# A change to a kernel

A Trainium2 kernel in Tile. Each change is traced through the code before it is run; then its result is given, and at the end why.

## The inputs

From the reference program:

~~~python
kernel_name = 'mk_conv_attn_hybrid_d2_conv_nchw128_f0ea8f'
~~~

The reference program's inputs, by name, type and shape:

~~~text
x: float32 [4, 128, 64, 64]
L0_conv_w_off: float32 [18, 128, 3, 3]
L0_conv_b_off: float32 [18]
L0_conv_w_mask: float32 [9, 128, 3, 3]
L0_conv_b_mask: float32 [9]
L0_conv_weight: float32 [128, 128, 3, 3]
L0_conv_bias: float32 [128]
L1_attn_rx_theta: float32 [8]
L1_attn_ry_theta: float32 [8]
L1_attn_w_comb: float32 [128, 128]
L1_attn_b_comb: float32 [128]
L1_attn_w1: float32 [512, 8]
L1_attn_b1: float32 [512]
L1_attn_w2: float32 [128, 512]
L1_attn_b2: float32 [128]
L1_attn_g1: float32 [128]
L1_attn_beta1: float32 [128]
L1_attn_g2: float32 [128]
L1_attn_beta2: float32 [128]
L1_ffn_router_w: float32 [128, 8]
L1_ffn_router_b: float32 [8]
L1_ffn_expert_w: float32 [8, 128, 128]
L1_ffn_expert_b: float32 [8, 128]
~~~

## The kernel

This version passes the check below. Parts that the changes do not touch are left out, as marked.

~~~python
import math
from contextlib import ExitStack
import concourse.bass as bass
import concourse.tile as tile
from concourse import mybir
from concourse.masks import make_identity
from concourse._compat import with_exitstack
F32 = mybir.dt.float32
I32 = mybir.dt.int32
F32R = mybir.dt.float32r
AF = mybir.ActivationFunctionType
ALU = mybir.AluOpType
AX = mybir.AxisListType
PE = mybir.EngineType.PE
DVE = mybir.EngineType.DVE
SP = mybir.EngineType.SP
POOL = mybir.EngineType.Pool
PSUM = bass.MemoryType.PSUM
DRAM = bass.MemoryType.DRAM
P = 128
C = 128
HH = 64
WW = 64
NPOS = HH * WW
NBLK = NPOS // P
CH = 512
NCH = NPOS // CH
KK = 9
HEADS = 16
HD = 8
NGRP = 4
FFN = 512
NE = 8
TW = WW + 3
LO = -2.0
HI = HH + 0.5
ROUND = 12582912.0
LAG = 2
SHARE = ((0, 2, 4, 6), (0, 1, 2, 3, 4, 5, 6)) * 2
NKT = 8
NP2 = 8
NV = 4
NF2 = 13
QW = 12
QG = 4 * QW
QR = HEADS * QW + 24
PI2_A = 6.28125
PI2_B = 2.0 * math.pi - PI2_A
SIN = (-0.1666666596354223, 0.00833324210801853, -0.00019822735835019672, 2.6347445557912756e-06)
class Beside:
    STEP = 1.82
    RATE = 0.44
    LATE = 0.50
    def __init__(self):
        self.now = self.credit = self.dve = self.pool = self.bank = 0.0
        self.lock = None
        self.rate = self.RATE
        self.queue = []
        self.deferred = []
    def later(self, when, emit):
        self.deferred.append((when, emit))
    def flush(self, until=None):
        while self.deferred:
            due = min(self.deferred, key=lambda d: d[0])
            if until is not None and due[0] > until:
                return
            self.deferred.remove(due)
            due[1]()
    def add(self, name, gen, rank, first=False):
        job = dict(name=name, gen=gen, rank=rank, late=not first, ready=self.now, need=None)
        if self._next(job):
            self.queue.append(job)
            self._sort()
    def _sort(self):
        self.queue.sort(key=lambda j: (j["rank"], j["late"]))
    def _next(self, job):
        job["need"] = next(job["gen"], None)
        return job["need"] is not None
    def _run(self, job):
        pe, dve, lat, hold, _ = job["need"]
        end = self.now
        if pe:
            end = self.now + 0.45 + pe
            self.credit -= pe
        if dve:
            self.dve = max(self.dve, end + (0.2 if pe else 0.0)) + dve
            end = self.dve
        if pe and hold is not None:
            self.bank = end
            self.lock = job if hold else None
        job["ready"] = end + lat if lat >= 0.0 and (pe or lat) else self.now
        self.floor = 0.0
        if not self._next(job):
            self.queue.remove(job)
        job["ready"] = max(job["ready"], self.floor)
    def _fits(self, job, backlog):
        pe, dve, lat, hold, after = job["need"]
        if max(job["ready"], after) > self.now + 0.3:
            return False
        if (dve or not pe) and self.dve - self.now > backlog:
            return False
        return not pe or hold is None or not (
            self.lock not in (None, job) or (self.lock is None and self.bank > self.now + 0.4)
        )
    def step(self, backlog):
        self.now += self.STEP
        self.flush(self.now)
        self.credit = min(self.credit + self.rate, self.RATE)
        for fills, limit in ((False, min(0.8, backlog)), (True, backlog), (False, backlog)):
            for _ in range(1 if fills else 8):
                job = next(
                    (j for j in self.queue
                     if (j["need"][0] > 0) == fills and self._fits(j, limit)), None
                )
                if job is None or (fills and self.credit - job["need"][0] < -self.LATE):
                    break
                self._run(job)
    def rank(self, name, rank):
        for j in self.queue:
            if j["name"] == name:
                j["rank"] = rank
        self._sort()
    def has(self, name):
        return any(j["name"] == name for j in self.queue)
    def force(self, name):
        job = next(j for j in self.queue if j["name"] == name)
        if self.lock not in (None, job):
            job = self.lock
        pe, dve, lat, hold, after = job["need"]
        self.now = max(self.now, job["ready"], after, self.dve - 2.0, self.bank if pe else 0.0)
        self.credit = 0.0
        self.flush(self.now)
        self._run(job)
    def gathered(self):
        self.pool = max(self.pool, self.now + 1.0) + 5.2
        return self.pool + 6.0
    def powered(self):
        self.pool = max(self.pool, self.dve + 0.2) + 1.1
        self.floor = self.pool + 0.3
    def drain(self, name=None):
        while True:
            self.flush()
            left = [j for j in self.queue if name is None or j["name"] == name]
            if not left:
                return
            job = left[0] if left[0]["need"][3] is None else self.lock or left[0]
            self._run(job)
FREE = -1.0
def need(pe=0.0, dve=0.0, lat=0.0, hold=False, after=0.0):
    return pe, dve, lat, hold, after
def ve(n, ops=1):
    return ops * (0.17 + n / 960.0)
MM256 = 0.44
MM128 = 0.23
def tr(n):
    return 0.13 + 0.115 * n
@with_exitstack
def kernel_body(
    ctx: ExitStack,
    tc: tile.TileContext,
# ... lines 161 to 179 left out
):
    nc = tc.nc
    NB = x.shape[0]
    xf = x.rearrange("b c h w -> b c (h w)")
    of = out.rearrange("b c h w -> b c (h w)")
    cpool = ctx.enter_context(tc.tile_pool(name="const", bufs=1))
    big = ctx.enter_context(tc.tile_pool(name="big", bufs=1))
    work = ctx.enter_context(tc.tile_pool(name="work", bufs=2))
    dram = ctx.enter_context(tc.tile_pool(name="table", bufs=1, space=DRAM))
    ps_s = ctx.enter_context(tc.tile_pool(name="ps_s", bufs=3, space=PSUM))
    ps_a = ctx.enter_context(tc.tile_pool(name="ps_a", bufs=1, space=PSUM))
    ps_m = ctx.enter_context(tc.tile_pool(name="ps_m", bufs=1, space=PSUM))
    beside = Beside()
    prepared = {}
    progress = {}
    featuring = []
    alone = []
    def misc(name):
        if alone:
            return ps_s.tile([P, 2, 512], F32, tag="sc", name=name)[:, 0, :]
        return ps_m.tile([P, 512], F32, tag="misc", name=name)
    def by_columns(dst, lhsT, rhs, start, stop):
        for c in range(0, P, 32):
            nc.tensor.matmul(
                dst[c : c + 32], lhsT=lhsT[:, c : c + 32], rhs=rhs, start=start, stop=stop
            )
    ident = cpool.tile([P, P], F32, name="ident")
    make_identity(nc, ident)
    expo = cpool.tile([P, 4], F32, name="expo")
    nc.vector.memset(expo, -0.5)
    def load(ap, shape, name):
        t = cpool.tile(shape, F32, name=name)
        nc.scalar.dma_start(out=t, in_=ap)
        return t
    def load_bc(ap, n, name):
        t = cpool.tile([P, n], F32, name=name)
        nc.scalar.dma_start(out=t, in_=ap.to_broadcast([P, n]))
        return t
    gm = load(gmean, [P, P], "gm")
    wom_sb = cpool.tile([P, KK, 32], F32, name="wom_sb")
    nc.vector.memset(wom_sb, 0.0)
    nc.scalar.dma_start(out=wom_sb[:, :, :27], in_=wom)
    bom_sb = cpool.tile([P, 1], F32, name="bom_sb")
    nc.vector.memset(bom_sb, 0.0)
    for c in range(4):
        nc.scalar.dma_start(out=bom_sb[32 * c : 32 * c + 27, :], in_=bom)
    grid_sb = load(grid, [P, NBLK, 18], "grid_sb")
    wconv_sb = load(wconv, [P, KK, C], "wconv_sb")
    bconv_sb = load(bconv.rearrange("o c -> c o"), [P, 1], "bconv_sb")
    rx_sb = load_bc(rx, HD, "rx_sb")
    ry_sb = load_bc(ry, HD, "ry_sb")
# ... lines 231 to 233 left out
    vec_sb = cpool.tile([P, 6, C], F32, name="vec_sb")
# ... lines 235 to 237 left out
    rw_sb = cpool.tile([P, 32], F32, name="rw_sb")
# ... lines 239 to 243 left out
    w1_4 = work.tile([32, FFN], F32, tag="f2", name="w1_4", bufs=NF2)
    for i in range(4):
        nc.scalar.dma_start(out=w1_4[HD * i : HD * (i + 1), :], in_=w1)
    is_lo = cpool.tile([32, 1], F32, name="is_lo")
    is_hi = cpool.tile([32, 1], F32, name="is_hi")
    pick = ident[:32, :32].rearrange("p (r l d) -> p l r d", l=2, d=HD)
    w1_h = work.tile([32, FFN], F32R, tag="f2", name="w1_h", bufs=NF2)
    w1_x = cpool.tile([32, FFN], F32R, name="w1_x")
    down = cpool.tile([P, NE], F32, name="down")
    for e in range(NE):
        nc.vector.memset(down[:, e : e + 1], float(NE - e))
    def cosine(dst, a, n, r, cost):
        nc.vector.tensor_scalar(n, a, 1.0 / (2.0 * math.pi), ROUND, ALU.mult, ALU.add)
        nc.vector.tensor_scalar(n, n, ROUND, None, ALU.subtract)
        yield need(dve=2 * cost)
        for part in (PI2_A, PI2_B):
            nc.vector.scalar_tensor_tensor(a, n, -part, a, ALU.mult, ALU.add)
        yield need(dve=3 * cost)
        nc.vector.tensor_scalar(n, a, -1.0, -math.pi / 2.0, ALU.mult, ALU.add)
        nc.vector.scalar_tensor_tensor(a, a, -math.pi / 2.0, n, ALU.add, ALU.max)
        yield need(dve=2 * cost)
        nc.vector.tensor_tensor(n, a, a, ALU.mult)
        nc.vector.tensor_scalar(r, n, -SIN[-1], None, ALU.mult)
        yield need(dve=(len(SIN) - 1) * cost)
        for c in SIN[-2::-1]:
            nc.vector.scalar_tensor_tensor(r, r, -c, n, ALU.add, ALU.mult)
        yield need(dve=cost)
        nc.vector.scalar_tensor_tensor(dst, r, -1.0, a, ALU.add, ALU.mult)
    def rsqrt(dst, var, eps, n, tag):
        t = work.tile([P, n], F32, tag=tag, name=tag)
        nc.vector.tensor_scalar(t, var, eps, None, ALU.add)
        beside.later(
            beside.dve, lambda: nc.gpsimd.tensor_tensor(dst, t, expo[:, :n], ALU.pow)
        )
        beside.powered()
    cry = cpool.tile([P, HD], F32, name="cry")
    cry_n = cpool.tile([P, HD], F32, name="cry_n")
    cry_r = cpool.tile([P, HD], F32, name="cry_r")
    def settle():
        nc.vector.tensor_reduce(is_hi, pick[:, 0], AX.XY, ALU.add)
        nc.vector.tensor_reduce(is_lo, pick[:, 1], AX.XY, ALU.add)
        nc.vector.tensor_copy(w1_h, w1_4)
        nc.vector.tensor_tensor(w1_4, w1_4, w1_h.bitcast(F32), ALU.subtract)
        nc.vector.tensor_scalar(w1_h, w1_h.bitcast(F32), is_hi, None, ALU.mult)
        nc.vector.scalar_tensor_tensor(w1_x, w1_4, is_lo, w1_h.bitcast(F32), ALU.mult, ALU.add)
        for _ in cosine(cry, ry_sb, cry_n, cry_r, 0.0):
            pass
    NFX = 2
    fxs = []
    for i in range(NFX):
        t = big.tile([P, 4, QR], F32, name=f"fx{i}")
        nc.gpsimd.memset(t, 0.0)
        h = t[:, :, : HEADS * QW].rearrange("p j (h d) -> p j h d", d=QW)
        nc.gpsimd.memset(h[:, :, :, HD : HD + 1], 1.0)
        fxs.append((t, h))
    NTAB = 2
    tabs = [dram.tile([TW * TW, 4 * C], F32, name=f"tab{i}") for i in range(NTAB)]
    zero = work.tile([P, 3, 4 * C], F32, tag="v", name="zero", bufs=NV)[:TW, :2]
    nc.gpsimd.memset(zero, 0.0)
    def borders(tab):
        tv = tab.rearrange("(y x) c -> y x c", x=TW)
        for s in (0, TW - 2):
            nc.sync.dma_start(out=tv[s : s + 2].rearrange("y x c -> x y c"), in_=zero)
            nc.sync.dma_start(out=tv[2 : TW - 2, s : s + 2, :], in_=zero[: TW - 4])
    def parked(shape, name, n=2):
        return [
            [dram.tile(shape, F32, name=f"{name}{i}_{c}") for c in range(NCH)] for i in range(n)
        ]
    x2d = parked([P, 4, C], "x2d", NB)
    fqd = parked([NGRP, P, 4, QG + 24], "fqd")
    kTd = parked([P * NGRP, CH], "kTd")
    qTd = parked([P * NGRP, CH], "qTd")
    xtd = parked([P, 4, C], "xtd", NB)
    rdd = parked([HEADS, HD, CH // HD], "rdd", NB)
    atd = parked([NGRP, P, CH], "atd", NB)
    etd = [
        [[dram.tile([P, 4, 4 * P], F32, name=f"etd{g}_{i}_{kt}") for kt in range(4)] for i in range(2)]
        for g in range(NGRP)
    ]
    def group_norm(b, xc, got):
        st = work.tile([P, 8, 6], F32, tag="gn_st", name=f"gn_st{b}")
        for i in range(8):
            yield need(dve=ve(512))
            nc.vector.bn_stats(st[:, i, :], xc[:, 512 * i : 512 * (i + 1)])
        yield need(dve=0.3, lat=0.3)
        mv = work.tile([P, 2], F32, tag="gn_mv", name=f"gn_mv{b}")
        nc.vector.bn_aggr(mv, st)
        yield need(pe=0.31, dve=0.4, lat=0.3)
        pm = misc(f"gn_pm{b}")
        nc.tensor.matmul(pm[:, 0:1], lhsT=gm, rhs=mv[:, 0:1], start=True, stop=True)
        mg = work.tile([P, 1], F32, tag="gn_mg", name=f"gn_mg{b}")
        nc.vector.tensor_copy(mg, pm[:, 0:1])
        d = work.tile([P, 1], F32, tag="gn_d", name=f"gn_d{b}")
        nc.vector.tensor_tensor(d, mv[:, 0:1], mg, ALU.subtract)
        nc.vector.scalar_tensor_tensor(d, d, d, mv[:, 1:2], ALU.mult, ALU.add)
        yield need(pe=0.31, dve=0.2, lat=0.2)
        pv = misc(f"gn_pv{b}")
        nc.tensor.matmul(pv[:, 0:1], lhsT=gm, rhs=d, start=True, stop=True)
        rs = work.tile([P, 1], F32, tag="gn_rs", name=f"gn_rs{b}")
        rsqrt(rs, pv[:, 0:1], 1e-5, 1, "gn_t")
        got.extend((mg, rs))
    def corner_table(b, xc, mg, rs, tab):
        tv = tab.rearrange("(y x) (k c) -> y x k c", x=TW, c=C)
        for ch in range(NBLK // 8):
# ... lines 348 to 350 left out
            tok = work.tile([P, 3, 4 * C], F32, tag="v", name=f"tok{b}_{ch}", bufs=NV)
            tok = tok.rearrange("p k (q c) -> p (k q) c", c=C)[:, :8]
            for i in range(0, 8, 4):
                yield need(pe=tr(4), dve=ve(512), lat=FREE)
                pt = misc(f"tok_ps{b}_{ch}_{i}")
                for n in range(4):
                    j = 8 * ch + i + n
                    nc.tensor.transpose(
                        pt[:, C * n : C * (n + 1)], xc[:, P * j : P * (j + 1)], ident
                    )
                nc.vector.tensor_copy(
                    tok[:, i : i + 4, :], pt.rearrange("p (i c) -> p i c", c=C)
                )
            def put(ch=ch, tok=tok):
                for par in range(2):
                    for k in range(4):
                        y0 = 16 * ch + par + 2 - k // 2
                        x0 = 2 - k % 2
                        queue = nc.scalar if b == 0 and k % 2 else nc.sync
                        queue.dma_start(
                            out=tv[y0 : y0 + 15 : 2, x0 : x0 + WW, k].rearrange("y x c -> x y c"),
                            in_=tok[WW * par : WW * (par + 1)],
                        )
            beside.later(beside.dve, put)
    def offsets(b, xn, idx, wt):
        xn3 = xn.rearrange("p (h w) -> p h w", w=WW)
        HB = NBLK // 2
        for half in range(2):
            blk = slice(HB * half, HB * (half + 1))
            def temp(name, n):
                return work.tile([P, HB, n], F32, tag="p2", name=f"{name}{b}_{half}", bufs=NP2)
            for n, k in enumerate((4, 0, 1, 2, 3, 5, 6, 7, 8)):
                for top in range(0, 8, 4):
                    last = n == KK - 1 and top == 4
                    yield need(pe=MM256, dve=ve(512) if last else 0.0, lat=0.2 if last else FREE, hold=not last)
                    if n == 0 and top == 0:
                        po = misc(f"om_ps{b}_{half}")
                        p3 = po.rearrange("p (h w) -> p h w", w=WW)
                    dy, dx = k // 3 - 1, k % 3 - 1
                    for c in range(4):
                        r0 = 32 * half + 8 * c
                        ra, rb_ = max(r0 + top, -dy), min(r0 + top + 4, HH - dy)
                        ca, cb = max(0, -dx), min(WW, WW - dx)
                        nc.tensor.matmul(
                            p3[32 * c : 32 * (c + 1), ra - r0 : rb_ - r0, ca:cb],
                            lhsT=wom_sb[:, k, :],
                            rhs=xn3[:, ra + dy : rb_ + dy, ca + dx : cb + dx],
                            start=(n == 0 and top == 0), stop=last,
                        )
            oc = work.tile([P, 512], F32, tag="p2", name=f"oc{b}_{half}", bufs=NP2)
            nc.vector.tensor_scalar(oc, po, bom_sb, None, ALU.add)
            yield need(pe=tr(4), dve=ve(432), lat=0.2)
            om = temp("om", 27)
            pt = misc(f"oc_ps{b}_{half}")
            for i in range(4):
                nc.tensor.transpose(
                    pt[:, P * i : P * (i + 1)], oc[:, P * i : P * (i + 1)], ident
                )
            nc.vector.tensor_copy(
                om.rearrange("p (c i) k -> p i c k", i=4),
                pt.rearrange("p (i c k) -> p i c k", c=4, k=32)[:, :, :, :27],
            )
            yield need(dve=ve(288, 2))
            mk = temp("mk", KK)
            nc.scalar.activation(mk, om[:, :, 18:27], AF.Exp, scale=-1.0)
            p = om[:, :, 0:18]
            nc.vector.tensor_tensor(p, p, grid_sb[:, blk, :], ALU.add)
            nc.vector.tensor_scalar(p, p, LO, HI, ALU.max, ALU.min)
            yield need(dve=ve(288, 3))
            fl, up, ix = temp("fl", 18), temp("up", 18), temp("ix", KK)
            nc.vector.tensor_scalar(fl, p, ROUND, None, ALU.add)
            nc.vector.tensor_scalar(fl, fl, ROUND, None, ALU.subtract)
            nc.vector.tensor_tensor(up, fl, p, ALU.is_gt)
            yield need(dve=ve(288, 2))
            nc.vector.tensor_tensor(fl, fl, up, ALU.subtract)
            nc.vector.tensor_tensor(p, p, fl, ALU.subtract)
            yield need(dve=ve(144, 3) + 0.6)
            def of_axis(t, a):
                return t.rearrange("p j (k a) -> p j k a", a=2)[:, :, :, a]
            nc.vector.tensor_scalar(mk, mk, 1.0, None, ALU.add)
            nc.vector.reciprocal(mk, mk)
            nc.vector.tensor_scalar(
                ix, of_axis(fl, 0), float(TW), 2.0 * TW + 2.0, ALU.mult, ALU.add
            )
            nc.vector.tensor_tensor(idx[:, blk, :], ix, of_axis(fl, 1), ALU.add)
            yield need(dve=ve(288))
            nc.vector.tensor_scalar(up, p, -1.0, 1.0, ALU.mult, ALU.add)
            for dy in range(2):
                yield need(dve=ve(144, 3), lat=0.2)
                nc.vector.tensor_tensor(ix, of_axis(p if dy else up, 0), mk, ALU.mult)
                for dx in range(2):
                    nc.vector.tensor_tensor(
                        wt[:, blk, :, 2 * dy + dx], ix, of_axis(p if dx else up, 1), ALU.mult
                    )
    def deform(b, tab, idx, wt):
        AHEAD = NV - 1
        units = [(j, kg) for j in range(NBLK) for kg in range(3)]
        def gather(j, kg):
            v = work.tile([P, 3, 4 * C], F32, tag="v", name=f"v{b}_{j}_{kg}", bufs=NV)
            for k in range(3):
                kk = 3 * kg + k
                nc.gpsimd.indirect_dma_start(
                    out=v[:, k, :], out_offset=None, in_=tab,
                    in_offset=bass.IndirectOffsetOnAxis(ap=idx[:, j, kk : kk + 1], axis=0),
                )
            return v, beside.gathered()
        def weigh(v, landed, j, kg):
            v4 = v.rearrange("p k (q c) -> p (k q) c", c=C)
            w12 = wt[:, j, 3 * kg : 3 * kg + 3, :].rearrange("p k q -> p (k q)")
            yield need(dve=ve(1536), after=landed)
            nc.vector.tensor_tensor(v4, v4, w12[:, :, None].to_broadcast([P, 12, C]), ALU.mult)
            yield need(dve=ve(768) + ve(384))
            nc.vector.tensor_tensor(v[:, :, : 2 * C], v[:, :, : 2 * C], v[:, :, 2 * C :], ALU.add)
            nc.vector.tensor_tensor(v[:, :, :C], v[:, :, :C], v[:, :, C : 2 * C], ALU.add)
        ahead = [gather(*units[n]) for n in range(AHEAD)]
        yield from weigh(*ahead[0], *units[0])
        for n, (j, kg) in enumerate(units):
            progress[b] = 0.1 + 0.9 * n / len(units)
            if n + AHEAD < len(units):
                ahead.append(gather(*units[n + AHEAD]))
            if n + 1 < len(units):
                yield from weigh(*ahead[1], *units[n + 1])
            v, _ = ahead.pop(0)
            ch, i = divmod(j, 4)
            if i == 0 and kg == 0:
                sT = big.tile([P, KK, CH], F32, tag="xs", name=f"sT{b}_{ch}")
                xr = work.tile([P, CH], F32, tag="p2", name=f"xr{b}_{ch}", bufs=NP2)
                nc.sync.dma_start(out=xr, in_=xf[b, :, CH * ch : CH * (ch + 1)])
            yield need(pe=tr(3), dve=ve(384), lat=FREE)
            pt = misc(f"sT_ps{b}_{j}_{kg}")
            for k in range(3):
                nc.tensor.transpose(pt[:, P * k : P * (k + 1)], v[:, k, :C], ident)
            nc.vector.tensor_copy(
                sT[:, 3 * kg : 3 * kg + 3, P * i : P * (i + 1)],
                pt[:, : 3 * P].rearrange("p (k c) -> p k c", c=P),
            )
            if i < 3 or kg < 2:
                continue
            for k in range(KK):
                for hf in range(2):
                    last = k == KK - 1 and hf == 1
                    yield need(pe=MM256, dve=ve(512) if last else 0.0, lat=0.2 if last else FREE, hold=not last)
                    if k == 0 and hf == 0:
                        po = misc(f"conv_ps{b}_{ch}")
                    by_columns(
                        po[:, 256 * hf : 256 * (hf + 1)], wconv_sb[:, k, :],
                        sT[:, k, 256 * hf : 256 * (hf + 1)], k == 0 and hf == 0, last,
                    )
            nc.vector.scalar_tensor_tensor(xr, po, bconv_sb, xr, ALU.add, ALU.add)
            while featuring:
                yield need(lat=1.0)
            yield need(pe=tr(4), dve=ve(512))
            pt = misc(f"x2_ps{b}_{ch}")
            for k in range(4):
                nc.tensor.transpose(pt[:, P * k : P * (k + 1)], xr[:, P * k : P * (k + 1)], ident)
            x2 = work.tile([P, 4, C], F32, tag="p2", name=f"x2_{b}_{ch}", bufs=NP2)
            nc.vector.tensor_copy(x2, pt.rearrange("p (i c) -> p i c", c=C))
            beside.later(beside.dve, lambda x2=x2, ch=ch: nc.sync.dma_start(out=x2d[b][ch], in_=x2))
            mean = work.tile([P, 4], F32, tag="lt_m", name=f"mean{b}_{ch}")
            rstd = work.tile([P, 4], F32, tag="lt_r", name=f"rstd{b}_{ch}")
            if b == 0:
                yield from features(b, ch, x2, mean, rstd)
            else:
                featuring.append(True)
                beside.add("prepare", features(b, ch, x2, mean, rstd), 0.5, True)
    def layer_norm_stats(src, mean, rstd, tag):
        mv = work.tile([P, 4, 2], F32, tag=f"{tag}_mv", name=f"{tag}_mv")
        for i in range(4):
            if i % 2 == 0:
                yield need(dve=2 * (ve(128) + 0.15))
            st = work.tile([P, 6], F32, tag=f"{tag}_st", name=f"{tag}_st", bufs=4)
            nc.vector.bn_stats(st, src[:, i, :])
            nc.vector.bn_aggr(mv[:, i, :], st)
        yield need(dve=0.2, lat=0.2)
        nc.vector.tensor_copy(mean, mv[:, :, 0])
        rsqrt(rstd, mv[:, :, 1], 1e-5, 4, f"{tag}_t")
    def normalized(dst, src, mean, rstd):
        for i in range(4):
            nc.vector.tensor_scalar(
                dst[:, i, :], src[:, i, :], mean[:, i : i + 1], rstd[:, i : i + 1],
                ALU.subtract, ALU.mult,
            )
    def features(b, ch, x2, mean, rstd):
        yield from layer_norm_stats(x2, mean, rstd, "lt")
        def temp(name, shape=(P, 4 * C), dt=F32):
            return work.tile(list(shape), dt, tag="p2", name=f"{name}{b}_{ch}", bufs=NP2)
        fx, f4 = fxs[ch % NFX]
        xt, a, n, r = temp("xt"), temp("ra"), temp("rn"), temp("rr")
        yield need(dve=ve(128, 4))
        normalized(xt.rearrange("p (i c) -> p i c", c=C), x2, mean, rstd)
        beside.later(
            beside.dve,
            lambda: nc.sync.dma_start(out=xtd[b][ch].rearrange("p i c -> p (i c)"), in_=xt),
        )
        yield need(dve=ve(512, 2))
        a8 = a.rearrange("p (h d) -> p h d", d=HD)
        x8 = xt.rearrange("p (h d) -> p h d", d=HD)
        nc.vector.tensor_tensor(a8, x8, rx_sb[:, None, :].to_broadcast([P, 64, HD]), ALU.add)
        yield from cosine(a, a, n, r, ve(512))
        c8 = a.rearrange("p (j h d) -> p j h d", j=4, d=HD)
        q8 = n.rearrange("p (j h d) -> p j h d", j=4, d=HD)
        yield need(dve=ve(64, 7))
        nc.vector.tensor_tensor(q8[:, :, :, 0], c8[:, :, :, 1], c8[:, :, :, 2], ALU.mult)
        for d in range(3, HD):
            nc.vector.tensor_tensor(q8[:, :, :, 0], q8[:, :, :, 0], c8[:, :, :, d], ALU.mult)
        yield need(dve=ve(64, 7), lat=0.2)
        nc.vector.tensor_tensor(q8[:, :, :, 1], c8[:, :, :, 0], c8[:, :, :, 1], ALU.mult)
        for d in range(2, HD):
            nc.vector.tensor_tensor(q8[:, :, :, d], q8[:, :, :, d - 1], c8[:, :, :, d], ALU.mult)
        beside.later(beside.dve, lambda: nc.gpsimd.tensor_copy(f4[:, :, :, :HD], q8))
        def put_values():
            for g in range(NGRP):
                nc.sync.dma_start(out=fqd[b % 2][ch][g], in_=fx[:, :, QG * g : QG * (g + 1) + 24])
        beside.later(beside.dve + 2.0, put_values)
        yield need(pe=tr(4), dve=ve(512, 2))
        pt = misc(f"fT_ps{b}_{ch}")
        for i in range(4):
            nc.tensor.transpose(pt[:, P * i : P * (i + 1)], n[:, P * i : P * (i + 1)], ident)
        hi, lo = temp("hiT"), temp("loT")
        nc.vector.tensor_copy(hi.bitcast(F32R), pt)
        nc.vector.tensor_tensor(lo.bitcast(F32R), pt, hi, ALU.subtract)
        def put(part, fT):
            kd = kTd[b % 2][ch].rearrange("(h l r d) n -> l r h d n", l=2, r=2, d=HD)
            qd = qTd[b % 2][ch].rearrange("(h r l d) n -> l r h d n", l=2, r=2, d=HD)
            for rep in range(2):
                nc.sync.dma_start(out=kd[part, rep], in_=fT)
                nc.sync.dma_start(out=qd[part, rep], in_=fT)
        beside.later(beside.dve - ve(512), lambda: put(0, hi))
        beside.later(beside.dve, lambda: put(1, lo))
        prepared[b, ch] = beside.dve + 7.0
        featuring.clear()
    def prepare(b):
        xs = big.tile([P, KK, CH], F32, tag="xs", name=f"xc{b}")
        xc = xs.rearrange("p k n -> p (k n)")[:, :NPOS]
        for i in range(4):
            nc.sync.dma_start(
                out=xc[:, 1024 * i : 1024 * (i + 1)], in_=xf[b, :, 1024 * i : 1024 * (i + 1)]
            )
        tab = tabs[b % NTAB]
# ... lines 590 to 592 left out
        yield need(lat=8.0)
        got = []
        yield from group_norm(b, xc, got)
        yield from corner_table(b, xc, *got, tab)
        idx = work.tile([P, NBLK, KK], I32, tag="idx", name=f"idx{b}", bufs=1)
        wt = work.tile([P, NBLK, KK, 4], F32, tag="wt", name=f"wt{b}", bufs=1)
        yield from offsets(b, xc, idx, wt)
        if b == 0:
            settle()
        yield from deform(b, tab, idx, wt)
    def bc4(v):
        return v[:, None, :].to_broadcast([P, 4, C])
    def temp2(name, shape=(P, 4, C)):
        return work.tile(list(shape), F32, tag="f2", name=name, bufs=NF2)
    def transposed(src, tag, got):
        yield need(pe=tr(4), dve=ve(512), lat=0.2)
        pt = misc(f"{tag}_ps")
        for i in range(4):
            nc.tensor.transpose(pt[:, P * i : P * (i + 1)], src[:, i, :], ident)
        t = temp2(f"{tag}T", (P, 512))
        nc.vector.tensor_copy(t, pt)
        got.append(t)
    def attention_out(b, ch, r, aT, a4):
        yield need(dve=ve(512))
        nc.vector.tensor_tensor(r, r, bc4(b_comb), ALU.add)
        yield need(dve=ve(512), lat=0.2)
        nc.vector.tensor_tensor(aT, aT, a4.rearrange("p i c -> p (i c)"), ALU.mult)
        for i in range(4):
            if i % 2 == 0:
                yield need(pe=2 * MM128, dve=ve(512) if i else 0.0, lat=0.0 if i else FREE, hold=not i)
            if i == 0:
                po = misc(f"ao_ps{b}_{ch}")
            by_columns(
                po[:, C * i : C * (i + 1)], aT[:, P * i : P * (i + 1)], wcomb_sb, True, True
            )
        nc.vector.tensor_tensor(r, r, po.rearrange("p (i c) -> p i c", c=C), ALU.add)
        m = work.tile([P, 4], F32, tag="ln_m", name=f"m1{b}_{ch}")
        rs = work.tile([P, 4], F32, tag="ln_r", name=f"r1{b}_{ch}")
        yield from layer_norm_stats(r, m, rs, "ln")
        yield need(dve=ve(128, 4))
        normalized(a4, r, m, rs)
        yield need(dve=ve(512, 2), lat=0.2)
        nc.vector.tensor_tensor(a4, a4, bc4(g1), ALU.mult)
        nc.vector.tensor_tensor(a4, a4, bc4(beta1), ALU.add)
    def feed_forward(b, ch, x4, a4):
        z3 = [
            work.tile([P, 4, HD], F32, tag=f"zf{k}", name=f"zf{k}{b}_{ch}") for k in range(3)
        ]
        zf = z3[0]
        yield need(dve=3 * ve(32))
        nc.vector.tensor_copy(zf, a4[:, :, :HD])
        yield from cosine(zf, *z3, ve(32))
        zx = work.tile([P, 4, 4, HD], F32, tag="zx", name=f"zx{b}_{ch}")
        yield need(dve=ve(32, 4), lat=0.2)
# ... lines 647 to 649 left out
        nc.vector.tensor_copy(zx[:, :, 1::2, :], zx[:, :, 0::2, :])
        yield need(pe=tr(4), dve=ve(512), lat=0.2)
        pz = misc(f"z_ps{b}_{ch}")
        for i in range(4):
            nc.tensor.transpose(
                pz[:32, P * i : P * (i + 1)], zx[:, i].rearrange("p l d -> p (l d)"), ident
            )
        zT = work.tile([32, 512], F32R, tag="f2", name=f"zT{b}_{ch}", bufs=NF2)
        nc.vector.tensor_copy(zT, pz[:32, :])
        hT = []
        for f in range(FFN // P):
            yield need(pe=0.43, dve=ve(512), lat=FREE if f < 3 else 0.2)
            ph = misc(f"h_ps{b}_{ch}_{f}")
            nc.tensor.matmul(ph, lhsT=w1_x[:, P * f : P * (f + 1)], rhs=zT, start=True, stop=True)
            h = temp2(f"h{b}_{ch}_{f}", (P, 512))
            nc.vector.tensor_scalar(h, ph, b1_sb[:, f : f + 1], 0.0, ALU.add, ALU.max)
            hT.append(h)
        yield need(dve=ve(512))
        nc.vector.tensor_tensor(a4, a4, bc4(b2), ALU.add)
        for i in range(4):
            for f in range(FFN // P):
                if f % 2 == 0:
                    last = i == 3 and f == 2
                    yield need(pe=2 * MM128, dve=ve(512) if last else 0.0, lat=0.0 if last else FREE, hold=not last)
                if i == 0 and f == 0:
                    pf = misc(f"f_ps{b}_{ch}")
                by_columns(
                    pf[:, C * i : C * (i + 1)], hT[f][:, P * i : P * (i + 1)], w2_sb[:, f, :],
                    f == 0, f == FFN // P - 1,
                )
        nc.vector.tensor_tensor(a4, a4, pf.rearrange("p (i c) -> p i c", c=C), ALU.add)
        m = work.tile([P, 4], F32, tag="ln_m", name=f"m2{b}_{ch}")
        rs = work.tile([P, 4], F32, tag="ln_r", name=f"r2{b}_{ch}")
        yield from layer_norm_stats(a4, m, rs, "ln")
        yield need(dve=ve(128, 4))
        normalized(a4, a4, m, rs)
        yield need(dve=ve(512, 2))
        nc.vector.tensor_tensor(a4, a4, bc4(g2), ALU.mult)
        nc.vector.tensor_tensor(a4, a4, bc4(beta2), ALU.add)
        yield need(dve=ve(512))
        nc.vector.tensor_tensor(x4, x4, a4, ALU.add)
    def experts(b, ch, x4):
        m = work.tile([P, 4], F32, tag="ln_m", name=f"m3{b}_{ch}")
        rs = work.tile([P, 4], F32, tag="ln_r", name=f"r3{b}_{ch}")
        yield from layer_norm_stats(x4, m, rs, "ln")
        yield need(dve=ve(128, 4), lat=0.2)
        u = temp2(f"u{b}_{ch}")
        normalized(u, x4, m, rs)
        got = []
        yield from transposed(u, f"u{b}_{ch}", got)
        uT = got.pop()
        def small(name, n=NE):
            return work.tile([P, 4, n] if n > 1 else [P, 4], F32, tag=name, name=f"{name}{b}_{ch}")
        def bcx(t):
            return t[:, :, None].to_broadcast([P, 4, NE])
# ... lines 705 to 707 left out
        yield need(pe=MM128, dve=ve(128), lat=0.2)
        pl = misc(f"l_ps{b}_{ch}")
        for i in range(4):
            nc.tensor.matmul(
                pl[32 * i : 32 * (i + 1), :P], lhsT=rw_sb, rhs=uT[:, P * i : P * (i + 1)],
                start=True, stop=True,
            )
        lT = work.tile([P, P], F32, tag="lT", name=f"lT{b}_{ch}")
        nc.vector.tensor_copy(lT, pl[:, :P])
        yield need(pe=tr(1), dve=ve(32, 3), lat=2.0)
        pt = misc(f"lt_ps{b}_{ch}")
        nc.tensor.transpose(pt[:, :P], lT, ident)
        nc.vector.tensor_tensor(
            lg, pt[:, :P].rearrange("p (i e) -> p i e", e=32)[:, :, :NE],
            rb_sb[:, None, :].to_broadcast([P, 4, NE]), ALU.add,
        )
        nc.vector.tensor_reduce(mx, lg, AX.X, ALU.max)
        nc.vector.tensor_tensor(lg, lg, bcx(mx), ALU.subtract)
        nc.scalar.activation(ex, lg, AF.Exp)
        for rnd in range(2):
            yield need(dve=ve(32, 7), lat=0.2)
            nc.vector.tensor_reduce(mx, ex, AX.X, ALU.max)
            nc.vector.tensor_tensor(eq, ex, bcx(mx), ALU.is_equal)
            nc.vector.tensor_tensor(eq, eq, down4, ALU.mult)
# ... lines 732 to 739 left out
        yield need(dve=ve(32, 3), lat=0.2)
# ... lines 741 to 743 left out
        yield need(pe=tr(4), dve=ve(512), lat=0.2)
# ... lines 745 to 789 left out
    def finish(b, ch):
        x4 = temp2(f"x4_{b}_{ch}")
# ... lines 792 to 795 left out
        rd = work.tile([P, CH // HD], F32, tag="rd", name=f"rd{b}_{ch}")
# ... lines 797 to 799 left out
        yield need(lat=4.0)
        yield need(dve=0.6, lat=0.1)
        nc.vector.reciprocal(rd, rd)
        yield need(lat=3.5)
        nc.sync.dma_start(out=rdd[b][ch].rearrange("h q n -> (h q) n"), in_=rd)
        yield need(lat=6.0)
# ... lines 806 to 813 left out
    def park_context(b, g, sc, cu):
        def put():
            nc.sync.dma_start(out=atd[b][sc][g], in_=cu)
            groups[b, sc] = groups.get((b, sc), 0) + 1
            if groups[b, sc] == NGRP:
                done.append((b, sc))
                if len(active) < 2:
                    beside.add("finish", finishing(), 1 + len(active))
        beside.later(beside.dve, put)
    def turn(es, run, t):
        b, g, sc = runs[run][:3]
        c, kt = divmod(t, 4)
        st = work.tile([P, 4, 4, P], F32, tag="st", name=f"st{run}_{t}", bufs=1)
        beside.dve = max(beside.dve, beside.now + 0.9)
# ... lines 828 to 833 left out
        turned = etd[g][sc % 2][kt].rearrange("(o i) r x -> r i o x", i=32)
        def put():
            for r in range(4):
                nc.sync.dma_start(
                    out=turned[r], in_=st[32 * r : 32 * (r + 1)].rearrange("p o h x -> p o (h x)")
                )
            turning.discard((g, sc % 2, kt))
        turning.add((g, sc % 2, kt))
        beside.later(beside.dve, put)
    def fetch(run, kt):
        if (runs[run][1], takes[run] % 2, kt) in turning:
            beside.flush()
        e = work.tile([P, 4, 4, P], F32, tag="et", name=f"et{run}_{kt}", bufs=2)
        nc.sync.dma_start(
            out=e.rearrange("p r h x -> p (r h x)"),
            in_=etd[runs[run][1]][takes[run] % 2][kt].rearrange("p r x -> p (r x)"),
        )
        fetched[run, kt] = e, beside.now + 12.0
# ... lines 852 to 872 left out
    def finishing():
        active.append(True)
        while done:
            yield from finish(*done.pop(0))
        active.pop()
    def load_keys(b, g, c):
        k = work.tile([P, CH], F32R, tag="kT", name=f"kT{b}_{g}_{c}", bufs=NKT)
        nc.sync.dma_start(out=k.bitcast(F32), in_=kTd[b % 2][c][P * g : P * (g + 1)])
        q = work.tile([P, 4, QG + 24], F32, tag="qf", name=f"qf{b}_{g}_{c}", bufs=NKT)
        nc.sync.dma_start(out=q, in_=fqd[b % 2][c][g])
        keys[b, g, c] = (k, q)
    def load_queries(run):
        b, g, sc = runs[run][:3]
        if run not in queries and (b, sc) in prepared:
            q = work.tile([P, CH], F32R, tag="qT", name=f"qT{run}", bufs=3)
            nc.sync.dma_start(out=q.bitcast(F32), in_=qTd[b % 2][sc][P * g : P * (g + 1)])
            queries[run] = q
    def scores(run, t):
        b, g = runs[run][:2]
        ps = [
            ps_s.tile([P, 2, 512], F32, tag="sc", name=f"sc{run}_{t}_{pr}") for pr in range(2)
# ... lines 894 to 904 left out
        for pr in range(2):
            e = work.tile([P, 2, 512], F32, tag="e", name=f"e{run}_{t}_{pr}", bufs=6)
# ... lines 907 to 909 left out
    def context(acc, run, t, es):
        b, g, _, ts, _ = runs[run]
        qf = keys[b, g, t // 4][1]
        for h in range(4):
            nc.tensor.matmul(
                acc[32 * h : 32 * (h + 1), :],
                lhsT=qf[:, t % 4, QW * h : QW * h + 32],
                rhs=es[h // 2][:, h % 2, :],
                start=(t == ts[0]), stop=(t == ts[-1]),
            )
    WHOLE, FIRST, MORE, LAST = range(4)
    every = range(NBLK)
    runs = []
    gives, takes = set(), {}
    for c in range(NCH):
        last = c == NCH - 1
# ... lines 926 to 953 left out
    def at_hand(step):
        run, t = steps[step]
        b, g, sc = runs[run][:3]
        if (b, g) == (0, 0):
            for c in (sc, t // 4):
                if prepared.get((b, c), beside.now + 1.0) > beside.now:
                    return False
                if (b, g, c) not in keys:
                    load_keys(b, g, c)
        load_queries(run)
        return True
    def left(run, c):
        ts = runs[run][3]
        used = [i for i, t in enumerate(ts) if t // 4 == c]
        return used[-1] if used else len(ts) - 6
# ... lines 969 to 971 left out
    beside.rate = 1.0
    with tc.manual_schedule(engines={PE, DVE, SP, POOL}):
        alone.append(True)
        beside.add("prepare", prepare(0), 2)
        while (0, 0) not in prepared:
# ... lines 977 to 979 left out
        while n < len(steps):
# ... lines 981 to 1009 left out
            if t == ts[0]:
                acc = ps_a.tile([P, 512], F32, tag="acc", name=f"acc{run}")
# ... lines 1012 to 1043 left out
            else:
                cu = work.tile([P, 512], F32, tag="cu", name=f"cu{run}")
# ... lines 1046 to 1054 left out
    def a(name):
        return np.asarray(i[name])
    def taps(w):
        return w.transpose(1, 2, 3, 0).reshape(C, KK, -1)
    def row(name):
        return a(name).reshape(1, -1)
# ... lines 1061 to 1065 left out
    ch = np.arange(C)
# ... lines 1067 to 1094 left out
def kernel(**inputs):
# ... lines 1096 to 1101 left out
    for name, t in host_layout(inputs).items():
        arrays[f"in_{name}_dram"] = t
        args.append(
            nc.dram_tensor(
# ... lines 1106 to 1109 left out
    args.append(nc.dram_tensor("out_0_dram", shape, F32, kind="ExternalOutput").ap())
# ... lines 1111 to 1115 left out
~~~

## The check

Each version is built for the chip and then run in the instruction-level simulator with its race detector on. The run must end, and the outputs must be finite and agree with the reference within bounds. A version can fail by a data race, a semaphore race, a deadlock, NaN or inf, wrong values, a read of memory that it has not written, or a refusal by the build. The simulator fills memory that was never written with NaN and refuses most reads of bytes that still belong to an earlier tile. Tile gives a tile its slot at its first write; tiles of one tag take their slots in the order in which the code first writes them, while other ready work may be reordered; a deadlock over slots is found when the kernel is built.

## Change 1, to the kernel above

~~~diff
--- before.py
+++ after.py
@@ -39,7 +39,7 @@
 SHARE = ((0, 2, 4, 6), (0, 1, 2, 3, 4, 5, 6)) * 2
 NKT = 8
 NP2 = 8
-NV = 4
+NV = 3
 NF2 = 13
 QW = 12
 QG = 4 * QW
@@ -123,11 +123,16 @@
     def has(self, name):
         return any(j["name"] == name for j in self.queue)
     def force(self, name):
-        job = next(j for j in self.queue if j["name"] == name)
-        if self.lock not in (None, job):
-            job = self.lock
-        pe, dve, lat, hold, after = job["need"]
-        self.now = max(self.now, job["ready"], after, self.dve - 2.0, self.bank if pe else 0.0)
+        def begin(job):
+            pe, dve, lat, hold, after = job["need"]
+            return max(self.now, job["ready"], after, self.dve - 2.0, self.bank if pe else 0.0)
+        jobs = [j for j in self.queue if j["name"] == name]
+        if self.lock in jobs:
+            jobs = [j for j in jobs if j is self.lock or not j["need"][0]]
+        elif self.lock is not None:
+            jobs = [self.lock]
+        job = min(jobs, key=begin)
+        self.now = begin(job)
         self.credit = 0.0
         self.flush(self.now)
         self._run(job)
@@ -316,6 +321,7 @@
     xtd = parked([P, 4, C], "xtd", NB)
     rdd = parked([HEADS, HD, CH // HD], "rdd", NB)
     atd = parked([NGRP, P, CH], "atd", NB)
+    smd = [dram.tile([32, KK, 4, 4, P], F32, name=f"smd{i}") for i in range(2)]
     etd = [
         [[dram.tile([P, 4, 4 * P], F32, name=f"etd{g}_{i}_{kt}") for kt in range(4)] for i in range(2)]
         for g in range(NGRP)
@@ -444,8 +450,10 @@
                     )
     def deform(b, tab, idx, wt):
         AHEAD = NV - 1
-        units = [(j, kg) for j in range(NBLK) for kg in range(3)]
-        def gather(j, kg):
+        units = [
+            (ch, kg, j) for ch in range(NCH) for kg in range(3) for j in range(4 * ch, 4 * ch + 4)
+        ]
+        def gather(_, kg, j):
             v = work.tile([P, 3, 4 * C], F32, tag="v", name=f"v{b}_{j}_{kg}", bufs=NV)
             for k in range(3):
                 kk = 3 * kg + k
@@ -454,7 +462,10 @@
                     in_offset=bass.IndirectOffsetOnAxis(ap=idx[:, j, kk : kk + 1], axis=0),
                 )
             return v, beside.gathered()
-        def weigh(v, landed, j, kg):
+        ahead = [gather(*units[n]) for n in range(AHEAD)]
+        for n, (ch, kg, j) in enumerate(units):
+            progress[b] = 0.1 + 0.9 * n / len(units)
+            v, landed = ahead.pop(0)
             v4 = v.rearrange("p k (q c) -> p (k q) c", c=C)
             w12 = wt[:, j, 3 * kg : 3 * kg + 3, :].rearrange("p k q -> p (k q)")
             yield need(dve=ve(1536), after=landed)
@@ -462,57 +473,72 @@
             yield need(dve=ve(768) + ve(384))
             nc.vector.tensor_tensor(v[:, :, : 2 * C], v[:, :, : 2 * C], v[:, :, 2 * C :], ALU.add)
             nc.vector.tensor_tensor(v[:, :, :C], v[:, :, :C], v[:, :, C : 2 * C], ALU.add)
-        ahead = [gather(*units[n]) for n in range(AHEAD)]
-        yield from weigh(*ahead[0], *units[0])
-        for n, (j, kg) in enumerate(units):
-            progress[b] = 0.1 + 0.9 * n / len(units)
+            if j % 4 == 0:
+                tr9 = work.tile([P, 3, 4, 4, 32], F32, tag="tr", name=f"tr{b}_{ch}_{kg}", bufs=1)
+            yield need(dve=ve(384))
+            for k in range(3):
+                nc.vector.transpose(
+                    out=tr9[:, k, :, j % 4, :],
+                    in_=v[:, k, :C].rearrange("p (c i) -> p c i", i=32),
+                )
             if n + AHEAD < len(units):
-                ahead.append(gather(*units[n + AHEAD]))
-            if n + 1 < len(units):
-                yield from weigh(*ahead[1], *units[n + 1])
-            v, _ = ahead.pop(0)
-            ch, i = divmod(j, 4)
-            if i == 0 and kg == 0:
-                sT = big.tile([P, KK, CH], F32, tag="xs", name=f"sT{b}_{ch}")
-                xr = work.tile([P, CH], F32, tag="p2", name=f"xr{b}_{ch}", bufs=NP2)
-                nc.sync.dma_start(out=xr, in_=xf[b, :, CH * ch : CH * (ch + 1)])
-            yield need(pe=tr(3), dve=ve(384), lat=FREE)
-            pt = misc(f"sT_ps{b}_{j}_{kg}")
-            for k in range(3):
-                nc.tensor.transpose(pt[:, P * k : P * (k + 1)], v[:, k, :C], ident)
-            nc.vector.tensor_copy(
-                sT[:, 3 * kg : 3 * kg + 3, P * i : P * (i + 1)],
-                pt[:, : 3 * P].rearrange("p (k c) -> p k c", c=P),
-            )
-            if i < 3 or kg < 2:
+                beside.later(beside.dve, lambda u=units[n + AHEAD]: ahead.append(gather(*u)))
+            if j % 4 < 3:
                 continue
-            for k in range(KK):
-                for hf in range(2):
-                    last = k == KK - 1 and hf == 1
-                    yield need(pe=MM256, dve=ve(512) if last else 0.0, lat=0.2 if last else FREE, hold=not last)
-                    if k == 0 and hf == 0:
-                        po = misc(f"conv_ps{b}_{ch}")
-                    by_columns(
-                        po[:, 256 * hf : 256 * (hf + 1)], wconv_sb[:, k, :],
-                        sT[:, k, 256 * hf : 256 * (hf + 1)], k == 0 and hf == 0, last,
+            while kg == 0 and len(featuring) > 1:
+                yield need(lat=1.0)
+            def put(ch=ch, kg=kg, tr9=tr9):
+                for o in range(4):
+                    nc.sync.dma_start(
+                        out=smd[ch % 2][:, 3 * kg : 3 * kg + 3, :, o].rearrange(
+                            "i k c n -> i (k c) n"
+                        ),
+                        in_=tr9[32 * o : 32 * (o + 1)].rearrange("p k c j t -> p (k c) (j t)"),
                     )
-            nc.vector.scalar_tensor_tensor(xr, po, bconv_sb, xr, ALU.add, ALU.add)
-            while featuring:
-                yield need(lat=1.0)
-            yield need(pe=tr(4), dve=ve(512))
-            pt = misc(f"x2_ps{b}_{ch}")
-            for k in range(4):
-                nc.tensor.transpose(pt[:, P * k : P * (k + 1)], xr[:, P * k : P * (k + 1)], ident)
-            x2 = work.tile([P, 4, C], F32, tag="p2", name=f"x2_{b}_{ch}", bufs=NP2)
-            nc.vector.tensor_copy(x2, pt.rearrange("p (i c) -> p i c", c=C))
-            beside.later(beside.dve, lambda x2=x2, ch=ch: nc.sync.dma_start(out=x2d[b][ch], in_=x2))
-            mean = work.tile([P, 4], F32, tag="lt_m", name=f"mean{b}_{ch}")
-            rstd = work.tile([P, 4], F32, tag="lt_r", name=f"rstd{b}_{ch}")
-            if b == 0:
-                yield from features(b, ch, x2, mean, rstd)
-            else:
+            beside.later(beside.dve, put)
+            if kg == 2:
+                while featuring:
+                    yield need(lat=1.0)
                 featuring.append(True)
-                beside.add("prepare", features(b, ch, x2, mean, rstd), 0.5, True)
+                beside.later(
+                    beside.dve + 0.1,
+                    lambda ch=ch: beside.add("prepare", convolved(b, ch), 0.5, True),
+                )
+    def convolved(b, ch):
+        xr = work.tile([P, CH], F32, tag="p2", name=f"xr{b}_{ch}", bufs=NP2)
+        nc.sync.dma_start(out=xr, in_=xf[b, :, CH * ch : CH * (ch + 1)])
+        yield need(lat=2.5)
+        sT = big.tile([P, KK, CH], F32, tag="xs", name=f"sT{b}_{ch}")
+        for c in range(4):
+            nc.sync.dma_start(
+                out=sT[32 * c : 32 * (c + 1)],
+                in_=smd[ch % 2][:, :, c].rearrange("i k o n -> i k (o n)"),
+            )
+        yield need(lat=6.0)
+        for k in range(KK):
+            for hf in range(2):
+                last = k == KK - 1 and hf == 1
+                yield need(pe=MM256, dve=ve(512) if last else 0.0, lat=0.2 if last else FREE, hold=not last)
+                if k == 0 and hf == 0:
+                    po = misc(f"conv_ps{b}_{ch}")
+                by_columns(
+                    po[:, 256 * hf : 256 * (hf + 1)], wconv_sb[:, k, :],
+                    sT[:, k, 256 * hf : 256 * (hf + 1)], k == 0 and hf == 0, last,
+                )
+        x4 = xr.rearrange("p (j o t) -> p o j t", o=4, t=32)
+        nc.vector.scalar_tensor_tensor(
+            x4, po.rearrange("p (o j t) -> p o j t", o=4, t=32), bconv_sb, x4, ALU.add, ALU.add
+        )
+        yield need(pe=tr(4), dve=ve(512))
+        pt = misc(f"x2_ps{b}_{ch}")
+        for k in range(4):
+            nc.tensor.transpose(pt[:, P * k : P * (k + 1)], xr[:, P * k : P * (k + 1)], ident)
+        x2 = work.tile([P, 4, C], F32, tag="p2", name=f"x2_{b}_{ch}", bufs=NP2)
+        nc.vector.tensor_copy(x2, pt.rearrange("p (i c) -> p i c", c=C))
+        beside.later(beside.dve, lambda: nc.sync.dma_start(out=x2d[b][ch], in_=x2))
+        mean = work.tile([P, 4], F32, tag="lt_m", name=f"mean{b}_{ch}")
+        rstd = work.tile([P, 4], F32, tag="lt_r", name=f"rstd{b}_{ch}")
+        yield from features(b, ch, x2, mean, rstd)
     def layer_norm_stats(src, mean, rstd, tag):
         mv = work.tile([P, 4, 2], F32, tag=f"{tag}_mv", name=f"{tag}_mv")
         for i in range(4):
~~~

### Trace

**1. Hunks in order.**
- `NV` goes from 4 to 3: tag `v` (`zero`, `tok`, the gathers) has three slots.
- `force` picks the earliest-starting job of a name instead of the first.
- `smd`: two DRAM tiles `[32, 9, 4, 4, 128]`.
- `deform`: units become (ch, kg, j); `gather` is called from a deferred lambda; PE transposes give way to `nc.vector.transpose` into `tr9` (tag `tr`, one slot); four DMAs per kg go to `smd`; `convolved` is queued as its own job.
- `convolved`: `xr` (tag `p2`), `sT` (tag `xs`) loaded from `smd`, the convolution, the x2 transposes, then `features`, for every b.

**2. Space.** One `v` tile is 3·512·4 = 6144 B per partition. `tr9` is 3·4·4·32·4 = 6144 B, one slot. The SBUF total is unchanged. `smd` is DRAM.

**3. Is the index arithmetic of the block transpose right?** Per the Trainium skill the VectorE transpose works on independent 32×32 blocks and does not span 128×128. The input `v[:, k, :C]` has positions on partitions. Partition block o and column block c give `tr9[32o+i, k, c, j, t] = v[32o+t, k, 32c+i]`, which is position 128j+32o+t and channel 32c+i. The output row is four runs of 32 with step 128 elements, matching the input's `[P,4,32]`. Input and output are both SBUF F32.

The put for o writes `smd[i, k, c, o, (j t)]`. The merge `(k c)` is regular: k step 2048 = 4·512. On the SBUF side `tr9[32*o : 32*(o+1)]` keeps the partition in dim 0. The load `sT[32c+i, k, (o n)]` from `smd[:, :, c]` has o step 128 and n contiguous, so column 128o+32j+t holds position 128j+32o+t.

The residual uses `"p (j o t) -> p o j t"` on `xr` and `"p (o j t) -> p o j t"` on `po`, so the permutation is undone before the x2 transposes. The values are right.

**4. Is all of `smd` written before `sT` reads it?** For ch=0, kg 0,1,2 fill k 0..2, 3..5, 6..8, each with o 0..3 and every c: complete. Emission order: `later(beside.dve, put)`, while `convolved` is added at `beside.dve + 0.1`, and `flush` takes the smallest due first. The reading DMA also comes after `yield need(lat=2.5)`. Writes precede reads in trace order, so Tile sees the DRAM dependency.

**5. Can `smd[ch % 2]` be overwritten early?** `len(featuring) > 1` looks dead: an append happens only after `while featuring` has emptied it, so the length is at most 1. Is the guard needed? For ch=2, kg=0, the put comes after ch=1's kg=2 passed `while featuring`, hence after `features(0)` ran `featuring.clear()`, hence after ch=0's `sT` loads were emitted. The write follows the reads in trace order. The useless guard costs nothing.

**6. `ahead.pop(0)` on an empty list?** Start: two gathers. n=0 pops u0 and defers gather u2; n=1 pops u1, leaving the list empty until the flush; n=2 pops u2. The deferral is due at `beside.dve` after unit 0's transposes. Before the pop at n=2, unit 1 runs three needs: ve(1536) ≈ 1.77, 1.54 for the adds, 0.57. The last one starts with dve at least 3.3 past the due time. In `force`, now ≥ dve − 2.0 and `flush(self.now)` precedes `_run`, so u2 is present. `drain` flushes everything each iteration. In `step` it needs dve − now ≤ backlog; the backlog argument is in left-out lines, but any value up to about 3 suffices, and gathers paced at 5.2 leave slack. At n=93 the last gather, u95, is deferred; n=94 and 95 add none.

**7. `v` slots.** At unit n's gather of n+2, the live tiles are n+1 and the new one; the slot reused is that of n−1, whose last reader, the DVE transpose, was emitted already. u3 takes u0's slot after unit 1's transposes. For `tok`, zero and tok0..tok3 rotate: tok2 takes zero's slot, tok3 takes tok0's. tok0's put is due two whole toks earlier in DVE time. Zero's readers come from `borders`, whose calls are not printed; reuse already occurred at tok3, now one tok earlier. No printed line places a reader between.

**8. `tr9` with one slot.** The next kg's first transpose comes after three needs, about 3.3 of DVE cost, while the put is due at the previous DVE end. The reasoning of step 6 emits the put first. The DVE then waits on the four DMAs through Tile, and those wait on work traced earlier, such as the DVE transposes and the earlier `sT` loads from the same `smd` tile.

**9. `p2`.** Per chunk: xr, x2, xt, ra, rn, rr, hiT, loT = 8 against `NP2 = 8`. The next `convolved` starts after `featuring.clear()`; its xr reuses the long-finished xr. `hi` and `lo` puts are deferred, but their slots come round only six tiles later.

**10. `xs` has one slot.** `sT(ch+1)` is first written after `features(ch)` ended, hence after conv(ch)'s matmuls. `sT(0)` follows `offsets`, the last reader of xc. At the batch boundary `prepare(1)` writes `xc1` at once; if it were added before `convolved(0, 7)` is flushed, `sT` would wait on an xc1 whose readers come later. Where `prepare(1)` is added is left out, so this stays open.

**11. `force` and the job gap.** After unit 95 the deform job ends, and the convolved job appears only at the next flush, so `min(jobs)` could meet an empty list if `force("prepare")` came just then. The calling loop is left out. `drain` flushes first and is safe. While deform spins on `featuring`, its ready grows by 1.0 each time, so `min` reaches the convolved job; `drain` sorts it first by rank 0.5 or `late` false. No livelock.

**12. PSUM.** Deform now uses no PE. `po` is held by `hold=not last`; under the lock `force` admits only that job or jobs without PE. `misc` has one tile, read by the DVE before the next allocation. The `scalar_tensor_tensor` has one PSUM input, as the Trainium skill permits.

**13. Weighing.** No printed line yields a fault. The riskiest new access is the reload of `sT` from `smd`, closed by the put being due before `beside.dve + 0.1`. The leftover risk is the deferred job at the end of a batch, in unseen lines: a build-time error or a slot deadlock. The forecast is a pass.

Verdict before the run: it passes the check (chance of passing: 70 in 100).

### Result

The version was refused by the build.

~~~text
AssertionError: scalar_tensor_tensor: in1 lowers to [[512, 128], [32, 4], [128, 4], [1, 32]], which has 3 free dimensions of more than one element; the compiler back end takes at most two besides the partition dimension (contiguous dimensions merge: slice or rearrange the operand so that they do, or issue one scalar_tensor_tensor per outer index) (the compiler back end: "ScalarTensorTensor instruction requires 2D or 3D inputs")
  line 138, in force: self._run(job)
  line 93, in _run: if not self._next(job):
  line 77, in _next: job["need"] = next(job["gen"], None)
  line 529, in convolved: nc.vector.scalar_tensor_tensor(
~~~

## Trying a fix

The build refuses operand `in1` of `scalar_tensor_tensor` in `convolved`. Its lowering `[[512, 128], [32, 4], [128, 4], [1, 32]]` is `x4 = xr.rearrange("p (j o t) -> p o j t", o=4, t=32)`: the pair [512, 128] is the partitions of `xr`, and o (step 32, count 4), j (step 128, count 4) and t (step 1, count 32) are three free dimensions. None merges: j would need step 32 to join t, and o would need step 512 to join j. At most two are taken. The old call passed plain `xr`, one contiguous run of 512. The change introduced the permuted view, which is also the output. Step 3 proved its values only. The repair must keep the permutation with two free dimensions per operand. Indexing o leaves `[P, 4, 32]` on `x4`, and a contiguous 128 columns of `po`, so four calls suffice, without a copy or another tile. The block transposes already have at most two.

~~~diff
--- before.py
+++ after.py
@@ -527,7 +527,9 @@
                 )
         x4 = xr.rearrange("p (j o t) -> p o j t", o=4, t=32)
-        nc.vector.scalar_tensor_tensor(
-            x4, po.rearrange("p (o j t) -> p o j t", o=4, t=32), bconv_sb, x4, ALU.add, ALU.add
-        )
+        for o in range(4):
+            nc.vector.scalar_tensor_tensor(
+                x4[:, o], po[:, P * o : P * (o + 1)].rearrange("p (j t) -> p j t", t=32),
+                bconv_sb, x4[:, o], ALU.add, ALU.add,
+            )
         yield need(pe=tr(4), dve=ve(512))
         pt = misc(f"x2_ps{b}_{ch}")
~~~

Each call now has at most two free dimensions, and the four cover disjoint columns of `xr`, together all 512, each in place with equal input and output patterns. No tile or slot is added. The build stopped at the first `convolved`, so later faults may still show: the single `xs` slot at the batch boundary and an empty job list in `force`, both resting on lines left out. A pass is more likely than not. Chance of passing: 72 in 100.

The patched version deadlocked.

~~~text
DeadlockException: Deadlock detected!
Tile sT0_7_5983 (needed by I-5984, InstDMACopy from kernel.py::513) is waiting for a slot of tag 'xs' of pool 'big' (bufs=1); all of that tag's slots are held by xc1_5958.
If the tiles on a line above must be live at the same time, raise bufs= for their tag or give some of them another tag.
  line 1139, in kernel: with _tile.TileContext(nc) as tc:
~~~

### A second try, on top of the first

The first fault is gone: tracing ran through every `convolved`, and the deadlock it hid now shows. It is step 10's open boundary. Tag `xs` of pool `big` has `bufs=1`. `xc1_5958` took the slot first, and `sT0_7_5983` waits for it. `prepare(1)` writes `xc` before its first yield, while its readers, `group_norm` to `offsets`, are traced later; tiles of one tag take their slots in the order in which the code first writes them. The change moved `sT` out of `deform` into a job queued after batch 0's last unit and delayed by `yield need(lat=2.5)`, so `prepare(1)`, likely added in a left-out line once `deform` ends or nears its end, gets ahead. The repair must hold back `xc` of batch b until batch b − 1's last chunk is prepared, which `prepared[b, ch]` records after its matmuls. Waiting inside `prepare` covers any point of adding; another 18 KiB slot is unneeded.

~~~diff
--- before.py
+++ after.py
@@ -609,4 +609,6 @@
         featuring.clear()
     def prepare(b):
+        while b and (b - 1, NCH - 1) not in prepared:
+            yield need(lat=1.0)
         xs = big.tile([P, KK, CH], F32, tag="xs", name=f"xc{b}")
         xc = xs.rearrange("p k n -> p (k n)")[:, :NPOS]
~~~

`xc1` is now first written after `features(0, 7)`, so `sT0_7` takes `xs` before it and its matmuls are already traced. `offsets` of batch 1 also no longer shares `p2` with that chunk. The new risk is the spin: `force` moves past it as its ready time grows, but `drain` would circle if `prepare(1)` sorted ahead of `convolved`. Rank 0.5 and `late` false speak against that; left-out lines keep some doubt. Chance of passing: 77 in 100.

The patched version passed the check.

The run confirms the patched version for the check; it was not run on a chip. The four-call split and the wait cure the two faults. The wait adds more order than `xs` needs: it lasts through `features(0, 7)`, though the tag needs only that chunk's matmuls traced. Where `prepare(1)` is added remains a guess at left-out lines, and so does the claim that `drain` cannot circle on the new wait: the pass shows only that it did not in this build.

## Why change 1 failed

The first deciding rule comes from the message: this instruction takes at most two free dimensions besides the partition. Before the change `xr` and `po` were passed flat.

The second fault's rule is Tile's: a slot is given at the first write, and it is free again only after the last access to its tile, here a read. With one slot, the next batch's `xc` must be written after the last `sT`. Before the change, batch 0's `deform` made `sT` and ran `features` in its own generator, so the last chunk was over when that job ended.

On a chip. The build refuses this version, so no program exists and nothing reaches a chip.

The trace in hindsight. Step 3 quoted both rearranges and settled only that the permutation is undone, concluding "The values are right." Step 12 passed the same instruction because it "has one PSUM input". Neither wrote the residual out in steps and counts, though the printed shapes sufficed.

Step 13's "No printed line yields a fault" is therefore false. Its leftover risk at the batch end was real: step 10 had described the slot order that the second run reported, and left it open because the call is not printed. Its condition was too narrow: `xc1` also gets ahead if `prepare(1)` is added after `convolved(0, 7)` but during its `yield need(lat=2.5)`, since `sT` is first written only after that wait. The split of `deform` into two jobs was printed, and it removed what had kept the last chunk ahead of the next batch.

Step 9's "six tiles later" is also wrong: with eight tiles per chunk and `NP2 = 8`, the slots of `hi` and `lo` return at the eighth following `p2` tile.

To carry over. When a change permutes an operand of `scalar_tensor_tensor` with `rearrange`, write out the step and count of each free dimension, merge the contiguous ones, and check that at most two remain for every operand, in addition to checking that the permutation is right. When it moves a tile of a one-slot tag into a deferred job, check that no other job can write its own tile of that tag first while readers of that tile are still to come behind the work that waits for the deferred one.
